# A change to a kernel

A Trainium2 kernel in Tile for eight cores. Each change is traced through the code before it is run; then its result is given, and at the end why.

## The inputs

From the reference program:

~~~python
kernel_name = 'mk_recurrent_d1_jaxref_r8_7c90e2'
~~~

The reference program's inputs, by name, type and shape, before any split over the cores:

~~~text
L0_attn_x: bfloat16 [4, 1024, 256]
L0_attn_q_w: bfloat16 [256, 256]
L0_attn_q_b: bfloat16 [256]
L0_attn_k_w: bfloat16 [256, 256]
L0_attn_k_b: bfloat16 [256]
L0_attn_v_w: bfloat16 [256, 256]
L0_attn_v_b: bfloat16 [256]
L0_attn_o_w: bfloat16 [256, 256]
L0_attn_o_b: bfloat16 [256]
L0_ffn_gate_w: bfloat16 [256, 8]
L0_ffn_fc1_w: bfloat16 [8, 256, 256]
L0_ffn_fc1_b: bfloat16 [8, 256]
L0_ffn_fc2_w: bfloat16 [8, 256, 256]
L0_ffn_fc2_b: bfloat16 [8, 256]
L0_ffn_alpha: bfloat16 [8]
~~~

## The kernel

This version passes the check below.

~~~python
from contextlib import ExitStack
import concourse.bass as bass
from concourse import mybir
F32 = mybir.dt.float32
BF16 = mybir.dt.bfloat16
U32 = mybir.dt.uint32
ACTF = mybir.ActivationFunctionType
ALU = mybir.AluOpType
ENG = mybir.EngineType
SHIFT = 38.0
EPS = 1e-5
def input_shard_spec():
    return {"L0_attn_x": (("core_a", "core_b"), None, None)}
def kernel(tc, ins, outs):
    nc = tc.nc
    out = outs[0]
    x = ins["L0_attn_x"]
    with ExitStack() as st:
        st.enter_context(nc.allow_low_precision(reason="bf16 operands, fp32 accumulation"))
        st.enter_context(nc.allow_non_contiguous_dma(reason="small bias loads"))
        sb = st.enter_context(tc.sbuf_pool(name="sb", bufs=1))
        wk = st.enter_context(tc.sbuf_pool(name="wk", bufs=2))
        pb = st.enter_context(tc.sbuf_pool(name="pb", bufs=3))
        big = st.enter_context(tc.psum_pool(name="big", bufs=3))
        sm = st.enter_context(tc.psum_pool(name="sm", bufs=1))
        dram = st.enter_context(tc.tile_pool(name="dr", bufs=1, space=bass.MemoryType.DRAM))
        xr = x[0].rearrange("(j p) d -> p j d", p=128)
        xa = sb.tile([128, 8, 256], BF16, name="xa")
        for t in range(4):
            js = slice(2 * t, 2 * t + 2)
            (nc.sync if t % 2 == 0 else nc.scalar).dma_start(out=xa[:, js, :], in_=xr[:, js, :])
        wnat = {}
        for i, n in enumerate(("q", "k", "v", "o")):
            wnat[n] = sb.tile([128, 2, 256], BF16, name=f"w{n}n")
        def load_w(eng, n):
            eng.dma_start(
                out=wnat[n][:],
                in_=ins[f"L0_attn_{n}_w"][:, :].rearrange("(c p) d -> p c d", p=128),
            )
        load_w(nc.sync, "q")
        load_w(nc.scalar, "k")
        qrow = sb.tile([1, 4, 4, 32], BF16, name="qrow")
        krow = sb.tile([1, 4, 4, 32], BF16, name="krow")
        kraw = sb.tile([1, 4, 4, 16], BF16, name="kraw")
        nc.vector.memset(qrow[:], 0.0)
        nc.vector.memset(krow[:], 0.0)
        nc.vector.memset(qrow[:, :, :, 0:1], 1.0)
        nc.vector.memset(krow[:, :, :, 17:18], 1.0)
        nc.gpsimd.dma_start(
            out=qrow[:, :, :, 1:17],
            in_=ins["L0_attn_q_b"][:].rearrange("(o t g d) -> o t g d", o=1, t=4, g=4),
        )
        nc.gpsimd.dma_start(
            out=kraw[:], in_=ins["L0_attn_k_b"][:].rearrange("(o t g d) -> o t g d", o=1, t=4, g=4)
        )
        load_w(nc.sync, "v")
        gwt = sb.tile([128, 2, 8], BF16, name="gwt")
        nc.scalar.dma_start(
            out=gwt[:], in_=ins["L0_ffn_gate_w"][:, :].rearrange("(c p) e -> p c e", p=128)
        )
        every = sb.tile([128, 4, 8, 256], BF16, name="every")
        cc = st.enter_context(
            tc.collective(replica_groups=[list(range(8))], shared_outs=[every[:]], sems=4)
        )
        pid = nc.partition_id()
        h = pid % 2
        xo = sb.tile([128, 4, 256], BF16, name="xo")
        xor = x[0].rearrange("(t p h) d -> h p t d", t=4, p=128, h=2)
        nc.scalar.dma_start(out=xo[:], in_=xor[bass.ds(h, 1)][0])
        f1 = sb.tile([128, 8, 2, 256], BF16, name="f1")
        f2 = sb.tile([128, 8, 2, 256], BF16, name="f2")
        for e in range(0, 8, 2):
            nc.sync.dma_start(
                out=f1[:, e : e + 2],
                in_=ins["L0_ffn_fc1_w"][e : e + 2].rearrange("e (c p) i -> p e c i", p=128),
            )
        fb1 = sb.tile([128, 8, 2], BF16, name="fb1")
        nc.sync.dma_start(
            out=fb1[:], in_=ins["L0_ffn_fc1_b"][:, :].rearrange("e (c p) -> p e c", p=128)
        )
        alp = sb.tile([128, 8], BF16, name="alp")
        nc.sync.dma_start(out=alp[:], in_=ins["L0_ffn_alpha"][:].partition_broadcast(128))
        vbb = sb.tile([128, 256], BF16, name="vbb")
        nc.scalar.dma_start(out=vbb[:], in_=ins["L0_attn_v_b"][:].partition_broadcast(128))
        load_w(nc.sync, "o")
        for e in range(0, 8, 4):
            nc.sync.dma_start(
                out=f2[:, e : e + 4],
                in_=ins["L0_ffn_fc2_w"][e : e + 4].rearrange("e (c p) i -> p e c i", p=128),
            )
        jlo = sb.tile([128, 128], F32, name="jlo")
        nc.gpsimd.iota(jlo[:, 0:64], [[2, 64]], base=0, channel_multiplier=0,
                       allow_small_or_imprecise_dtypes=True)
        nc.gpsimd.iota(jlo[:, 64:128], [[2, 64]], base=1, channel_multiplier=0,
                       allow_small_or_imprecise_dtypes=True)
        pidx = sb.tile([128, 1], F32, name="pidx")
        nc.gpsimd.iota(pidx[:], [[0, 1]], base=0, channel_multiplier=1,
                       allow_small_or_imprecise_dtypes=True)
        irow = sb.tile([1, 128], F32, name="irow")
        nc.gpsimd.iota(irow[:], [[2, 128]], base=0, channel_multiplier=0,
                       allow_small_or_imprecise_dtypes=True)
        idc = sb.tile([128, 128], F32, name="idc")
        nc.gpsimd.iota(idc[:], [[1, 128]], base=0, channel_multiplier=0,
                       allow_small_or_imprecise_dtypes=True)
        ident = sb.tile([128, 128], BF16, name="ident")
        nc.vector.tensor_scalar(out=ident[:], in0=idc[:], scalar1=pidx[:], scalar2=None,
                                op0=ALU.is_equal)
        hsrc = sb.tile([128, 2], F32, name="hsrc")
        nc.vector.memset(hsrc[:, 0:1], 0.0)
        nc.vector.memset(hsrc[:, 1:2], 1.0)
        hv = sb.tile([128, 1], F32, name="hv")
        nc.vector.tensor_copy(out=hv[:], in_=hsrc[:, bass.ds(h, 1)])
        nc.vector.tensor_scalar(out=jlo[:, 0:64], in0=jlo[:, 0:64], scalar1=hv[:], scalar2=None,
                                op0=ALU.add)
        nc.vector.tensor_scalar(out=jlo[:, 64:128], in0=jlo[:, 64:128], scalar1=hv[:],
                                scalar2=None, op0=ALU.subtract)
        perm = sb.tile([128, 128], BF16, name="perm")
        nc.vector.tensor_scalar(out=perm[:], in0=jlo[:], scalar1=pidx[:], scalar2=None,
                                op0=ALU.is_equal)
        one1 = sb.tile([1, 128], BF16, name="one1")
        nc.vector.memset(one1[:], 1.0)
        e17r = sb.tile([1, 4, 32], BF16, name="e17r")
        e0r = sb.tile([1, 4, 32], BF16, name="e0r")
        nc.vector.memset(e17r[:], 0.0)
        nc.vector.memset(e17r[:, :, 17:18], 1.0)
        nc.vector.memset(e0r[:], 0.0)
        nc.vector.memset(e0r[:, :, 0:1], -1.0)
        jrow16 = sb.tile([1, 128], BF16, name="jrow16")
        irow16 = sb.tile([1, 128], BF16, name="irow16")
        nc.vector.tensor_copy(out=jrow16[:], in_=jlo[0:1, :])
        nc.vector.tensor_scalar(out=irow16[:], in0=irow[:], scalar1=hv[0:1, :], scalar2=None,
                                op0=ALU.add)
        nc.vector.tensor_scalar(out=krow[:, :, :, 1:17], in0=kraw[:], scalar1=0.25, scalar2=None,
                                op0=ALU.mult)
        thr = sb.tile([128, 1], F32, name="thr")
        for g in range(4):
            nc.gpsimd.iota(thr[32 * g : 32 * g + 32, :], [[0, 1]], base=0, channel_multiplier=4,
                           allow_small_or_imprecise_dtypes=True)
        mhalf = sb.tile([128, 4], F32, name="mhalf")
        nc.vector.memset(mhalf[:], -0.5)
        mA = sb.tile([128, 2, 128], BF16, name="mA")
        mB = sb.tile([128, 2, 64], BF16, name="mB")
        def mask_consts():
            for b in range(2):
                thb = sb.tile([128, 1], F32, name=f"thb{b}")
                nc.vector.tensor_scalar(out=thb[:], in0=thr[:], scalar1=2.0 * b, scalar2=hv[:],
                                        op0=ALU.add, op1=ALU.add)
                nc.vector.tensor_scalar(out=mB[:, b, :], in0=jlo[:, 0:64], scalar1=thb[:],
                                        scalar2=None, op0=ALU.is_equal)
                nc.vector.tensor_scalar(out=mA[:, b, :], in0=jlo[:], scalar1=thb[:],
                                        scalar2=-1.0e30, op0=ALU.is_gt, op1=ALU.mult)
        par = sb.tile([128, 8], F32, name="par")
        nc.gpsimd.iota(par[:], [[1, 8]], base=0, channel_multiplier=0,
                       allow_small_or_imprecise_dtypes=True)
        wqT = sb.tile([128, 2, 16, 32], BF16, name="wqT")
        wkT = sb.tile([128, 2, 16, 32], BF16, name="wkT")
        nc.gpsimd.memset(wqT[:], 0.0)
        nc.gpsimd.memset(wkT[:], 0.0)
        VA = sb.tile([128, 8, 16, 17], BF16, name="VA")
        nc.gpsimd.memset(VA[:, :, :, 0:1], 1.0)
        ones = sb.tile([128, 128], BF16, name="ones")
        nc.gpsimd.memset(ones[:], 1.0)
        cmb = sb.tile([128, 4, 32], BF16, name="cmb")
        nc.gpsimd.memset(cmb[:], 0.0)
        cT = sb.tile([128, 4, 128], BF16, name="cT")
        nc.gpsimd.memset(cT[:], 0.0)
        fb2 = sb.tile([128, 256], BF16, name="fb2")
        nc.gpsimd.memset(fb2[:], 0.0)
        nc.gpsimd.dma_start(out=fb2[0:8, :], in_=ins["L0_ffn_fc2_b"][:, :])
        obr = sb.tile([128, 256], BF16, name="obr")
        nc.gpsimd.memset(obr[:], 0.0)
        nc.gpsimd.dma_start(out=obr[0:1, :], in_=ins["L0_attn_o_b"][:].partition_broadcast(1))
        PO = [sb.tile([128, 4, 4, 128], BF16, name=f"po{i}") for i in range(2)]
        for p_ in PO:
            nc.gpsimd.memset(p_[:], 0.0)
        st.enter_context(tc.manual_schedule(engines={ENG.PE, ENG.Activation}))
        CQ = sb.tile([128, 4, 128], F32, name="CQ")
        CK = sb.tile([128, 4, 128], F32, name="CK")
        def cq_ck():
            cp = big.tile([128, 2, 4, 128], F32, name="big", tag="big")
            for T in range(4):
                nc.tensor.matmul(out=cp[:, 0, T, :], lhsT=qrow[:, T].rearrange("o g d -> o (g d)"),
                                 rhs=one1[:], start=True, stop=False)
                nc.tensor.matmul(out=cp[:, 0, T, :], lhsT=e17r[:].rearrange("o g d -> o (g d)"),
                                 rhs=jrow16[:], start=False, stop=True)
                nc.tensor.matmul(out=cp[:, 1, T, :], lhsT=krow[:, T].rearrange("o g d -> o (g d)"),
                                 rhs=one1[:], start=True, stop=False)
                nc.tensor.matmul(out=cp[:, 1, T, :], lhsT=e0r[:].rearrange("o g d -> o (g d)"),
                                 rhs=irow16[:], start=False, stop=True)
            nc.scalar.activation(out=CQ[:], in_=cp[:, 0], func=ACTF.Copy)
            nc.scalar.activation(out=CK[:], in_=cp[:, 1], func=ACTF.Copy)
        wvT = sb.tile([128, 2, 256], BF16, name="wvT")
        woT = sb.tile([128, 2, 256], BF16, name="woT")
        def wtrans(n):
            ps = sm.tile([128, 2, 256], BF16, name="mm", tag="mm")
            for oc in range(2):
                for kc in range(2):
                    nc.tensor.transpose(
                        out=ps[:, kc, oc * 128 : (oc + 1) * 128],
                        in_=wnat[n][:, oc, kc * 128 : (kc + 1) * 128],
                        identity=ident[:],
                    )
            if n in "qk":
                nc.scalar.activation(
                    out=(wqT if n == "q" else wkT)[:, :, :, 1:17],
                    in_=ps[:].rearrange("p c (h d) -> p c h d", d=16),
                    func=ACTF.Copy, scale=1.0 if n == "q" else 0.25,
                )
            else:
                nc.scalar.activation(out=(wvT if n == "v" else woT)[:], in_=ps[:], func=ACTF.Copy)
        xn = sb.tile([128, 8, 256], BF16, name="xn")
        xnT = sb.tile([128, 2, 8, 128], BF16, name="xnT")
        QT = sb.tile([128, 4, 8, 128], BF16, name="QT")
        KT = sb.tile([128, 4, 4, 128], BF16, name="KT")
        def ln(t):
            st6 = wk.tile([128, 2, 6], F32, name="st6")
            mv = wk.tile([128, 2, 2], F32, name="mv")
            rs = wk.tile([128, 2], F32, name="rs")
            for i in range(2):
                nc.vector.bn_stats(out=st6[:, i, :], in_=xa[:, 2 * t + i, :])
                nc.vector.bn_aggr(out=mv[:, i, :], in_=st6[:, i, :])
            nc.vector.tensor_scalar(out=rs[:], in0=mv[:, :, 1], scalar1=EPS, scalar2=None,
                                    op0=ALU.add)
            nc.gpsimd.tensor_tensor(out=rs[:], in0=rs[:], in1=mhalf[:, 0:2], op=ALU.pow)
            for i in range(2):
                nc.vector.tensor_scalar(
                    out=xn[:, 2 * t + i, :], in0=xa[:, 2 * t + i, :], scalar1=mv[:, i, 0:1],
                    scalar2=rs[:, i : i + 1], op0=ALU.subtract, op1=ALU.mult,
                )
        def trans(t):
            ps = big.tile([128, 2, 2, 128], F32, name="big", tag="big")
            for kc in range(2):
                for i in range(2):
                    nc.tensor.matmul(
                        out=ps[:, kc, i, :], lhsT=xn[:, 2 * t + i, kc * 128 : (kc + 1) * 128],
                        rhs=perm[:], start=True, stop=True,
                    )
            nc.scalar.activation(out=xnT[:, :, 2 * t : 2 * t + 2, :], in_=ps[:], func=ACTF.Copy)
        def qkv(t):
            qp = big.tile([128, 4, 256], F32, name="big", tag="big")
            for T in range(4):
                for kc in range(2):
                    nc.tensor.matmul(
                        out=qp[:, T, :], lhsT=wqT[:, kc, 4 * T : 4 * T + 4, :],
                        rhs=xnT[:, kc, 2 * t : 2 * t + 2, :], start=kc == 0, stop=kc == 1,
                    )
            nc.vector.tensor_tensor(
                out=QT[:, :, 2 * t : 2 * t + 2, :],
                in0=qp[:].rearrange("p t (j c) -> p t j c", j=2),
                in1=CQ[:].unsqueeze(2).to_broadcast([128, 4, 2, 128]), op=ALU.add,
            )
            kv = big.tile([128, 2, 512], F32, name="big", tag="big")
            kp = kv[:, 0].rearrange("p (t c) -> p t c", t=4)
            for T in range(4):
                for kc in range(2):
                    nc.tensor.matmul(
                        out=kp[:, T, :], lhsT=wkT[:, kc, 4 * T : 4 * T + 4, :],
                        rhs=xnT[:, kc, 2 * t : 2 * t + 2, 0:64], start=kc == 0, stop=kc == 1,
                    )
            vp = kv[:, 1].rearrange("p (j c) -> p j c", j=2)
            for i in range(2):
                for kc in range(2):
                    nc.tensor.matmul(
                        out=vp[:, i, :], lhsT=xnT[:, kc, 2 * t + i, :], rhs=wvT[:, kc, :],
                        start=kc == 0, stop=kc == 1,
                    )
            nc.vector.tensor_tensor(out=KT[:, :, t, :], in0=kp, in1=CK[:], op=ALU.add)
            nc.vector.tensor_tensor(
                out=VA[:, 2 * t : 2 * t + 2, :, 1:17],
                in0=vp.rearrange("p j (h d) -> p j h d", d=16),
                in1=vbb[:].rearrange("p (h d) -> p h d", d=16).unsqueeze(1).to_broadcast(
                    [128, 2, 16, 16]),
                op=ALU.add,
            )
        xoT = sb.tile([128, 2, 512], BF16, name="xoT")
        G = sb.tile([128, 8, 512], BF16, name="G")
        fb1f = sb.tile([128, 8, 2], F32, name="fb1f")
        def router_pe():
            ps = big.tile([128, 2, 512], F32, name="big", tag="big")
            for kc in range(2):
                for J in range(8):
                    nc.tensor.matmul(
                        out=ps[:, kc, 64 * J : 64 * J + 64],
                        lhsT=xa[:, J, kc * 128 : (kc + 1) * 128], rhs=perm[:, 0:64],
                        start=True, stop=True)
            nc.scalar.activation(out=xoT[:], in_=ps[:], func=ACTF.Copy)
            lgp = sm.tile([128, 5, 8], F32, name="mm", tag="mm")
            for t in range(4):
                for kc in range(2):
                    nc.tensor.matmul(out=lgp[:, t, :], lhsT=xoT[:, kc, 128 * t : 128 * t + 128],
                                     rhs=gwt[:, kc, :], start=kc == 0, stop=kc == 1)
            for kc in range(2):
                nc.tensor.matmul(out=lgp[:, 4, :], lhsT=ones[:], rhs=gwt[:, kc, :],
                                 start=kc == 0, stop=kc == 1)
            return lgp
        def router_dve(lgp):
            nc.vector.tensor_copy(out=fb1f[:], in_=fb1[:])
            st2 = sb.tile([128, 4, 6], F32, name="st2")
            mv2 = sb.tile([128, 4, 2], F32, name="mv2")
            rs2 = sb.tile([128, 4], F32, name="rs2")
            for t in range(4):
                nc.vector.bn_stats(out=st2[:, t, :], in_=xo[:, t, :])
                nc.vector.bn_aggr(out=mv2[:, t, :], in_=st2[:, t, :])
            nc.vector.tensor_scalar(out=rs2[:], in0=mv2[:, :, 1], scalar1=EPS, scalar2=None,
                                    op0=ALU.add)
            nc.gpsimd.tensor_tensor(out=rs2[:], in0=rs2[:], in1=mhalf[:], op=ALU.pow)
            gs = sb.tile([128, 8], F32, name="gs")
            nc.vector.tensor_copy(out=gs[:], in_=lgp[:, 4, :])
            lg = sb.tile([128, 4, 8], F32, name="lg")
            nmg = sb.tile([128, 4, 8], F32, name="nmg")
            bc = [128, 4, 8]
            nc.vector.tensor_tensor(out=nmg[:], in0=gs[:].unsqueeze(1).to_broadcast(bc),
                                    in1=mv2[:, :, 0:1].to_broadcast(bc), op=ALU.mult)
            nc.vector.tensor_tensor(out=lg[:], in0=lgp[:, 0:4, :], in1=nmg[:], op=ALU.subtract)
            nc.vector.tensor_tensor(out=lg[:], in0=lg[:],
                                    in1=rs2[:].unsqueeze(2).to_broadcast(bc), op=ALU.mult)
            mx = sb.tile([128, 4, 8], F32, name="mx")
            mi = sb.tile([128, 4, 8], U32, name="mi")
            for t in range(4):
                nc.vector.max(out=mx[:, t, :], in_=lg[:, t, :])
                nc.vector.max_index(out=mi[:, t, :], in_max=mx[:, t, :], in_values=lg[:, t, :])
            mif = sb.tile([128, 4, 2], F32, name="mif")
            nc.vector.tensor_copy(out=mif[:], in_=mi[:, :, 0:2])
            dl = sb.tile([128, 4], F32, name="dl")
            ex = sb.tile([128, 4], F32, name="ex")
            w12 = sb.tile([128, 4, 2], F32, name="w12")
            nc.vector.tensor_tensor(out=dl[:], in0=mx[:, :, 1], in1=mx[:, :, 0], op=ALU.subtract)
            nc.scalar.activation(out=ex[:], in_=dl[:], func=ACTF.Exp)
            nc.vector.tensor_scalar(out=dl[:], in0=ex[:], scalar1=1.0, scalar2=None, op0=ALU.add)
            nc.vector.reciprocal(out=w12[:, :, 0], in_=dl[:])
            nc.vector.tensor_tensor(out=w12[:, :, 1], in0=ex[:], in1=w12[:, :, 0], op=ALU.mult)
            oh = sb.tile([128, 4, 2, 8], F32, name="oh")
            bc4 = [128, 4, 2, 8]
            nc.vector.tensor_tensor(
                out=oh[:], in0=par[:].unsqueeze(1).unsqueeze(1).to_broadcast(bc4),
                in1=mif[:].unsqueeze(3).to_broadcast(bc4), op=ALU.is_equal)
            nc.vector.tensor_tensor(out=oh[:], in0=oh[:],
                                    in1=w12[:].unsqueeze(3).to_broadcast(bc4), op=ALU.mult)
            nc.vector.tensor_tensor(out=lg[:], in0=oh[:, :, 0, :], in1=oh[:, :, 1, :], op=ALU.add)
            nc.vector.tensor_tensor(out=cmb[:, :, 0:8], in0=lg[:],
                                    in1=alp[:].unsqueeze(1).to_broadcast(bc), op=ALU.mult)
        def router_out():
            cps = sm.tile([32, 4, 128], BF16, name="mm", tag="mm")
            for t in range(4):
                nc.tensor.transpose(out=cps[:, t, :], in_=cmb[:, t, :], identity=ident[:])
            nc.vector.tensor_copy(out=cT[0:32], in_=cps[:])
            cd = dram.tile([8, 512], BF16, name="cd")
            nc.sync.dma_start(out=cd[:], in_=cT[0:8].rearrange("p t c -> p (t c)"))
            for e in range(0, 8, 4):
                nc.sync.dma_start(out=G[:, e : e + 4], in_=cd[e : e + 4, :].partition_broadcast(128))
        hT = sb.tile([128, 8, 2, 512], BF16, name="hT")
        def ffn1(e):
            hp = big.tile([128, 2, 512], F32, name="big", tag="big")
            for ic in range(2):
                for kc in range(2):
                    nc.tensor.matmul(
                        out=hp[:, ic, :], lhsT=f1[:, e, kc, ic * 128 : (ic + 1) * 128],
                        rhs=xnT[:, kc, :, 0:64], start=kc == 0, stop=kc == 1,
                    )
            for ic in range(2):
                nc.scalar.activation(out=hT[:, e, ic, :], in_=hp[:, ic, :], func=ACTF.Gelu,
                                     bias=fb1f[:, e, ic : ic + 1])
            nc.vector.tensor_tensor(
                out=hT[:, e], in0=hT[:, e], in1=G[:, e].unsqueeze(1).to_broadcast([128, 2, 512]),
                op=ALU.mult)
        gt = sb.tile([128, 4, 256], F32, name="gt")
        def ffn2(t):
            box = {}
            def first():
                box["fp"] = sm.tile([128, 256], F32, name="mm", tag="mm")
                nc.tensor.matmul(out=box["fp"][:], lhsT=cT[:, t, :], rhs=fb2[:], start=True,
                                 stop=False)
            def mid(e, ic):
                nc.tensor.matmul(
                    out=box["fp"][:], lhsT=hT[:, e, ic, 128 * t : 128 * t + 128],
                    rhs=f2[:, e, ic, :], start=False, stop=e == 7 and ic == 1)
            def last():
                th = wk.tile([128, 256], F32, name="th")
                nc.scalar.activation(out=th[:], in_=box["fp"][:], func=ACTF.Tanh, scale=0.5)
                nc.vector.scalar_tensor_tensor(out=gt[:, t, :], in0=th[:], scalar=1.0,
                                               in1=box["fp"][:], op0=ALU.add, op1=ALU.mult)
            l = [first]
            for e in range(8):
                for ic in range(2):
                    l.append(lambda e=e, ic=ic: mid(e, ic))
            l.append(last)
            return l
        oaccs = {}
        Ps = {}
        aTs = {}
        def qk_exp(t, J):
            imm = float(128 * J - 256 * t) - SHIFT
            odd = J == 2 * t + 1
            w = 64 if odd else 128
            lo = 128 - w
            P = PO[t % 2] if odd else pb.tile([128, 4, 4, 128], BF16, name="P")
            Ps[t, J] = P
            for gp in range(2):
                s = big.tile([128, 2, 512], F32, name="big", tag="big")
                for T in range(4):
                    for g2 in range(2):
                        g = 2 * gp + g2
                        nc.tensor.matmul(
                            out=s[:, g2, T * w : T * w + w],
                            lhsT=QT[32 * g : 32 * g + 32, T, J, :],
                            rhs=KT[32 * g : 32 * g + 32, T, t, lo:128],
                            start=T == 0, stop=T == 3 and J < 2 * t,
                            tile_position=(32 * g, 0), skip_group_check=True,
                        )
                if J >= 2 * t:
                    for b in range(2):
                        for g2 in range(2):
                            g = 2 * gp + g2
                            nc.tensor.matmul(
                                out=s[:, g2, 0 : 4 * w].rearrange(
                                    "p (t c) -> p t c", t=4)[:, :, 0:64],
                                lhsT=mA[32 * g : 32 * g + 32, b, :],
                                rhs=mB[32 * g : 32 * g + 32, b, :].unsqueeze(1).to_broadcast(
                                    [32, 4, 64]),
                                start=False, stop=b == 1,
                                tile_position=(32 * g, 0), skip_group_check=True,
                            )
                nc.scalar.activation(
                    out=P[:, 2 * gp : 2 * gp + 2, :, lo:128],
                    in_=s[:, :, 0 : 4 * w].rearrange("p g (t c) -> p g t c", t=4),
                    func=ACTF.Exp, bias=imm)
        def pv(t, J):
            if J == 0:
                oaccs[t] = sm.tile([128, 16, 17], F32, name="oacc", tag="oacc")
            P = Ps.pop((t, J))
            for T in range(4):
                for g in range(4):
                    hd = 4 * T + g
                    nc.tensor.matmul(
                        out=oaccs[t][:, hd, :], lhsT=P[:, g, T, :], rhs=VA[:, J, hd, :],
                        start=J == 0 and hd == 0, stop=J == 2 * t + 1, skip_group_check=True)
        def norm(t):
            oacc = oaccs[t]
            rc = wk.tile([128, 16, 1], F32, name="rc")
            nc.vector.reciprocal(out=rc[:], in_=oacc[:, :, 0:1])
            at = wk.tile([128, 16, 16], BF16, name="at")
            nc.vector.tensor_tensor(out=at[:], in0=oacc[:, :, 1:17],
                                    in1=rc[:].to_broadcast([128, 16, 16]), op=ALU.mult)
            return at
        def trans_o(t, at):
            aps = sm.tile([128, 2, 128], BF16, name="mm", tag="mm")
            atf = at[:].rearrange("p h d -> p (h d)")
            for kc in range(2):
                nc.tensor.transpose(out=aps[:, kc, :], in_=atf[:, kc * 128 : (kc + 1) * 128],
                                    identity=ident[:])
            aTs[t] = sb.tile([128, 2, 128], BF16, name=f"aT{t}")
            nc.vector.tensor_copy(out=aTs[t][:], in_=aps[:])
        def final(t):
            sp = sm.tile([128, 256], F32, name="mm", tag="mm")
            nc.tensor.matmul(out=sp[:], lhsT=onr[:], rhs=obr[:], start=True, stop=False)
            for kc in range(2):
                nc.tensor.matmul(out=sp[:], lhsT=aTs[t][:, kc, :], rhs=woT[:, kc, :], start=False,
                                 stop=kc == 1)
            v = wk.tile([128, 256], F32, name="v")
            nc.vector.scalar_tensor_tensor(out=v[:], in0=gt[:, t, :], scalar=0.5, in1=sp[:],
                                           op0=ALU.mult, op1=ALU.mult)
            ot = sb.tile([128, 256], BF16, name=f"ot{t}")
            nc.vector.tensor_tensor(out=ot[:], in0=v[:], in1=xo[:, t, :], op=ALU.add)
            n = cc.remote_dma_broadcast_einops(every[:, t], ot[:], remote_sem=cc.sems[t],
                                               repeat="R p f -> S p R f")
            cc.wait_inc(cc.sems[t], n, acquire=[every[:, t]])
            orr = out[:, :, :].rearrange("b (t p h) d -> t p b (h d)", t=4, p=128, h=2)
            nc.sync.dma_start(out=orr[t], in_=every[:, t].rearrange("p (b h) d -> p b (h d)", h=2))
        onr = ones
        ln(0)
        wtrans("q")
        trans(0)
        wtrans("k")
        ln(1)
        cq_ck()
        wtrans("v")
        trans(1)
        qkv(0)
        ln(2)
        mask_consts()
        qk_exp(0, 0)
        ln(3)
        trans(2)
        trans(3)
        qk_exp(0, 1)
        pv(0, 0)
        lgp = router_pe()
        router_dve(lgp)
        qkv(1)
        pv(0, 1)
        at = norm(0)
        router_out()
        qk_exp(1, 0)
        trans_o(0, at)
        qkv(2)
        qk_exp(1, 1)
        pv(1, 0)
        wtrans("o")
        qk_exp(1, 2)
        pv(1, 1)
        qkv(3)
        qk_exp(1, 3)
        pv(1, 2)
        ffn1(0)
        pv(1, 3)
        at = norm(1)
        for e in range(1, 8):
            ffn1(e)
            if e == 1:
                trans_o(1, at)
        units = [(2, J) for J in range(6)] + [(3, J) for J in range(8)]
        fill = ffn2(0)
        fill.append(lambda: final(0))
        fill += ffn2(1)
        fill.append(lambda: final(1))
        fill += ffn2(2)
        fill3 = ffn2(3)
        prev = None
        box = {}
        for k, (t, J) in enumerate(units):
            qk_exp(t, J)
            if prev is not None:
                pv(*prev)
                if prev == (2, 5):
                    box["at"] = norm(2)
            take = 7 if k < 2 else 9
            if k == 8:
                while fill:
                    fill.pop(0)()
                trans_o(2, box["at"])
            elif k == 9:
                final(2)
                fill = fill3
            for _ in range(min(take if t < 3 else 5, len(fill))):
                fill.pop(0)()
            prev = (t, J)
        pv(*prev)
        at = norm(3)
        while fill:
            fill.pop(0)()
        trans_o(3, at)
        final(3)
~~~

## The check

Each version is built for the chip and then run in the instruction-level simulator with its race detector on. The run must end, and the outputs must be finite and agree with the reference within bounds. A version can fail by a data race, a semaphore race, a deadlock, NaN or inf, wrong values, a read of memory that it has not written, or a refusal by the build. The simulator fills memory that was never written with NaN and refuses most reads of bytes that still belong to an earlier tile. Tile gives a tile its slot at its first write; tiles of one tag take their slots in the order in which the code first writes them, while other ready work may be reordered; a deadlock over slots is found when the kernel is built.

## Change 1, to the kernel above

~~~diff
--- before.py
+++ after.py
@@ -24,6 +24,8 @@
         big = st.enter_context(tc.psum_pool(name="big", bufs=3))
         sm = st.enter_context(tc.psum_pool(name="sm", bufs=1))
         dram = st.enter_context(tc.tile_pool(name="dr", bufs=1, space=bass.MemoryType.DRAM))
+        st.enter_context(tc.manual_schedule(
+            engines={ENG.PE, ENG.Activation, ENG.DVE, ENG.Pool}))
         xr = x[0].rearrange("(j p) d -> p j d", p=128)
         xa = sb.tile([128, 8, 256], BF16, name="xa")
         for t in range(4):
@@ -88,58 +90,67 @@
                 out=f2[:, e : e + 4],
                 in_=ins["L0_ffn_fc2_w"][e : e + 4].rearrange("e (c p) i -> p e c i", p=128),
             )
+        def iota(ap, pat, base=0, cm=0):
+            nc.gpsimd.iota(ap, pat, base=base, channel_multiplier=cm,
+                           allow_small_or_imprecise_dtypes=True)
+        pidx = sb.tile([128, 1], F32, name="pidx")
+        idc = sb.tile([128, 128], F32, name="idc")
         jlo = sb.tile([128, 128], F32, name="jlo")
-        nc.gpsimd.iota(jlo[:, 0:64], [[2, 64]], base=0, channel_multiplier=0,
-                       allow_small_or_imprecise_dtypes=True)
-        nc.gpsimd.iota(jlo[:, 64:128], [[2, 64]], base=1, channel_multiplier=0,
-                       allow_small_or_imprecise_dtypes=True)
-        pidx = sb.tile([128, 1], F32, name="pidx")
-        nc.gpsimd.iota(pidx[:], [[0, 1]], base=0, channel_multiplier=1,
-                       allow_small_or_imprecise_dtypes=True)
         irow = sb.tile([1, 128], F32, name="irow")
-        nc.gpsimd.iota(irow[:], [[2, 128]], base=0, channel_multiplier=0,
-                       allow_small_or_imprecise_dtypes=True)
-        idc = sb.tile([128, 128], F32, name="idc")
-        nc.gpsimd.iota(idc[:], [[1, 128]], base=0, channel_multiplier=0,
-                       allow_small_or_imprecise_dtypes=True)
+        thr = sb.tile([128, 1], F32, name="thr")
+        par = sb.tile([128, 8], F32, name="par")
+        mhalf = sb.tile([128, 4], F32, name="mhalf")
+        hsrc = sb.tile([128, 2], F32, name="hsrc")
+        wqT = sb.tile([128, 2, 16, 32], BF16, name="wqT")
+        wkT = sb.tile([128, 2, 16, 32], BF16, name="wkT")
+        VA = sb.tile([128, 8, 16, 17], BF16, name="VA")
+        ones = sb.tile([128, 128], BF16, name="ones")
+        cmb = sb.tile([128, 4, 32], BF16, name="cmb")
+        cT = sb.tile([128, 4, 128], BF16, name="cT")
+        fb2 = sb.tile([128, 256], BF16, name="fb2")
+        obr = sb.tile([128, 256], BF16, name="obr")
+        PO = [sb.tile([128, 4, 4, 128], BF16, name=f"po{i}") for i in range(2)]
+        one1 = sb.tile([1, 128], BF16, name="one1")
+        e17r = sb.tile([1, 4, 32], BF16, name="e17r")
+        e0r = sb.tile([1, 4, 32], BF16, name="e0r")
         ident = sb.tile([128, 128], BF16, name="ident")
+        hv = sb.tile([128, 1], F32, name="hv")
+        perm = sb.tile([128, 128], BF16, name="perm")
+        jrow16 = sb.tile([1, 128], BF16, name="jrow16")
+        irow16 = sb.tile([1, 128], BF16, name="irow16")
+        mA = sb.tile([128, 2, 128], BF16, name="mA")
+        mB = sb.tile([128, 2, 64], BF16, name="mB")
+        iota(pidx[:], [[0, 1]], cm=1)
+        iota(idc[:], [[1, 128]])
+        iota(jlo[:, 0:64], [[2, 64]])
+        iota(jlo[:, 64:128], [[2, 64]], base=1)
+        nc.vector.memset(hsrc[:, 0:1], 0.0)
+        nc.vector.memset(hsrc[:, 1:2], 1.0)
+        nc.vector.memset(mhalf[:], -0.5)
+        nc.vector.memset(wqT[:], 0.0)
         nc.vector.tensor_scalar(out=ident[:], in0=idc[:], scalar1=pidx[:], scalar2=None,
                                 op0=ALU.is_equal)
-        hsrc = sb.tile([128, 2], F32, name="hsrc")
-        nc.vector.memset(hsrc[:, 0:1], 0.0)
-        nc.vector.memset(hsrc[:, 1:2], 1.0)
-        hv = sb.tile([128, 1], F32, name="hv")
-        nc.vector.tensor_copy(out=hv[:], in_=hsrc[:, bass.ds(h, 1)])
-        nc.vector.tensor_scalar(out=jlo[:, 0:64], in0=jlo[:, 0:64], scalar1=hv[:], scalar2=None,
-                                op0=ALU.add)
-        nc.vector.tensor_scalar(out=jlo[:, 64:128], in0=jlo[:, 64:128], scalar1=hv[:],
-                                scalar2=None, op0=ALU.subtract)
-        perm = sb.tile([128, 128], BF16, name="perm")
-        nc.vector.tensor_scalar(out=perm[:], in0=jlo[:], scalar1=pidx[:], scalar2=None,
-                                op0=ALU.is_equal)
-        one1 = sb.tile([1, 128], BF16, name="one1")
-        nc.vector.memset(one1[:], 1.0)
-        e17r = sb.tile([1, 4, 32], BF16, name="e17r")
-        e0r = sb.tile([1, 4, 32], BF16, name="e0r")
-        nc.vector.memset(e17r[:], 0.0)
-        nc.vector.memset(e17r[:, :, 17:18], 1.0)
-        nc.vector.memset(e0r[:], 0.0)
-        nc.vector.memset(e0r[:, :, 0:1], -1.0)
-        jrow16 = sb.tile([1, 128], BF16, name="jrow16")
-        irow16 = sb.tile([1, 128], BF16, name="irow16")
-        nc.vector.tensor_copy(out=jrow16[:], in_=jlo[0:1, :])
-        nc.vector.tensor_scalar(out=irow16[:], in0=irow[:], scalar1=hv[0:1, :], scalar2=None,
-                                op0=ALU.add)
-        nc.vector.tensor_scalar(out=krow[:, :, :, 1:17], in0=kraw[:], scalar1=0.25, scalar2=None,
-                                op0=ALU.mult)
-        thr = sb.tile([128, 1], F32, name="thr")
-        for g in range(4):
-            nc.gpsimd.iota(thr[32 * g : 32 * g + 32, :], [[0, 1]], base=0, channel_multiplier=4,
-                           allow_small_or_imprecise_dtypes=True)
-        mhalf = sb.tile([128, 4], F32, name="mhalf")
-        nc.vector.memset(mhalf[:], -0.5)
-        mA = sb.tile([128, 2, 128], BF16, name="mA")
-        mB = sb.tile([128, 2, 64], BF16, name="mB")
+        nc.gpsimd.memset(wkT[:], 0.0)
+        nc.gpsimd.memset(one1[:], 1.0)
+        nc.gpsimd.memset(e17r[:], 0.0)
+        nc.gpsimd.memset(e17r[:, :, 17:18], 1.0)
+        nc.gpsimd.memset(e0r[:], 0.0)
+        nc.gpsimd.memset(e0r[:, :, 0:1], -1.0)
+        iota(irow[:], [[2, 128]])
+        def c_perm():
+            nc.vector.tensor_copy(out=hv[:], in_=hsrc[:, bass.ds(h, 1)])
+            nc.vector.tensor_scalar(out=jlo[:, 0:64], in0=jlo[:, 0:64], scalar1=hv[:],
+                                    scalar2=None, op0=ALU.add)
+            nc.vector.tensor_scalar(out=jlo[:, 64:128], in0=jlo[:, 64:128], scalar1=hv[:],
+                                    scalar2=None, op0=ALU.subtract)
+            nc.vector.tensor_scalar(out=perm[:], in0=jlo[:], scalar1=pidx[:], scalar2=None,
+                                    op0=ALU.is_equal)
+        def c_rows():
+            nc.vector.tensor_copy(out=jrow16[:], in_=jlo[0:1, :])
+            nc.vector.tensor_scalar(out=irow16[:], in0=irow[:], scalar1=hv[0:1, :], scalar2=None,
+                                    op0=ALU.add)
+            nc.vector.tensor_scalar(out=krow[:, :, :, 1:17], in0=kraw[:], scalar1=0.25,
+                                    scalar2=None, op0=ALU.mult)
         def mask_consts():
             for b in range(2):
                 thb = sb.tile([128, 1], F32, name=f"thb{b}")
@@ -149,31 +160,22 @@
                                         scalar2=None, op0=ALU.is_equal)
                 nc.vector.tensor_scalar(out=mA[:, b, :], in0=jlo[:], scalar1=thb[:],
                                         scalar2=-1.0e30, op0=ALU.is_gt, op1=ALU.mult)
-        par = sb.tile([128, 8], F32, name="par")
-        nc.gpsimd.iota(par[:], [[1, 8]], base=0, channel_multiplier=0,
-                       allow_small_or_imprecise_dtypes=True)
-        wqT = sb.tile([128, 2, 16, 32], BF16, name="wqT")
-        wkT = sb.tile([128, 2, 16, 32], BF16, name="wkT")
-        nc.gpsimd.memset(wqT[:], 0.0)
-        nc.gpsimd.memset(wkT[:], 0.0)
-        VA = sb.tile([128, 8, 16, 17], BF16, name="VA")
-        nc.gpsimd.memset(VA[:, :, :, 0:1], 1.0)
-        ones = sb.tile([128, 128], BF16, name="ones")
-        nc.gpsimd.memset(ones[:], 1.0)
-        cmb = sb.tile([128, 4, 32], BF16, name="cmb")
-        nc.gpsimd.memset(cmb[:], 0.0)
-        cT = sb.tile([128, 4, 128], BF16, name="cT")
-        nc.gpsimd.memset(cT[:], 0.0)
-        fb2 = sb.tile([128, 256], BF16, name="fb2")
-        nc.gpsimd.memset(fb2[:], 0.0)
-        nc.gpsimd.dma_start(out=fb2[0:8, :], in_=ins["L0_ffn_fc2_b"][:, :])
-        obr = sb.tile([128, 256], BF16, name="obr")
-        nc.gpsimd.memset(obr[:], 0.0)
-        nc.gpsimd.dma_start(out=obr[0:1, :], in_=ins["L0_attn_o_b"][:].partition_broadcast(1))
-        PO = [sb.tile([128, 4, 4, 128], BF16, name=f"po{i}") for i in range(2)]
-        for p_ in PO:
-            nc.gpsimd.memset(p_[:], 0.0)
-        st.enter_context(tc.manual_schedule(engines={ENG.PE, ENG.Activation}))
+        def pool1():
+            for g in range(4):
+                iota(thr[32 * g : 32 * g + 32, :], [[0, 1]], cm=4)
+            nc.gpsimd.memset(VA[:, :, :, 0:1], 1.0)
+        def pool2():
+            nc.gpsimd.memset(PO[0][:, :, :, 0:64], 0.0)
+            nc.gpsimd.memset(ones[:], 1.0)
+            iota(par[:], [[1, 8]])
+        def pool3():
+            nc.gpsimd.memset(cmb[:], 0.0)
+            nc.gpsimd.memset(cT[:], 0.0)
+            nc.gpsimd.memset(fb2[:], 0.0)
+            nc.gpsimd.dma_start(out=fb2[0:8, :], in_=ins["L0_ffn_fc2_b"][:, :])
+            nc.gpsimd.memset(obr[:], 0.0)
+            nc.gpsimd.dma_start(out=obr[0:1, :], in_=ins["L0_attn_o_b"][:].partition_broadcast(1))
+            nc.gpsimd.memset(PO[1][:, :, :, 0:64], 0.0)
         CQ = sb.tile([128, 4, 128], F32, name="CQ")
         CK = sb.tile([128, 4, 128], F32, name="CK")
         def cq_ck():
@@ -212,7 +214,8 @@
         xnT = sb.tile([128, 2, 8, 128], BF16, name="xnT")
         QT = sb.tile([128, 4, 8, 128], BF16, name="QT")
         KT = sb.tile([128, 4, 4, 128], BF16, name="KT")
-        def ln(t):
+        lnb = {}
+        def ln_stats(t):
             st6 = wk.tile([128, 2, 6], F32, name="st6")
             mv = wk.tile([128, 2, 2], F32, name="mv")
             rs = wk.tile([128, 2], F32, name="rs")
@@ -222,6 +225,9 @@
             nc.vector.tensor_scalar(out=rs[:], in0=mv[:, :, 1], scalar1=EPS, scalar2=None,
                                     op0=ALU.add)
             nc.gpsimd.tensor_tensor(out=rs[:], in0=rs[:], in1=mhalf[:, 0:2], op=ALU.pow)
+            lnb[t] = (mv, rs)
+        def ln_apply(t):
+            mv, rs = lnb[t]
             for i in range(2):
                 nc.vector.tensor_scalar(
                     out=xn[:, 2 * t + i, :], in0=xa[:, 2 * t + i, :], scalar1=mv[:, i, 0:1],
@@ -236,20 +242,24 @@
                         rhs=perm[:], start=True, stop=True,
                     )
             nc.scalar.activation(out=xnT[:, :, 2 * t : 2 * t + 2, :], in_=ps[:], func=ACTF.Copy)
-        def qkv(t):
-            qp = big.tile([128, 4, 256], F32, name="big", tag="big")
+        qps = {}
+        kvs = {}
+        def q_mm(t):
+            qp = qps[t] = big.tile([128, 4, 256], F32, name="big", tag="big")
             for T in range(4):
                 for kc in range(2):
                     nc.tensor.matmul(
                         out=qp[:, T, :], lhsT=wqT[:, kc, 4 * T : 4 * T + 4, :],
                         rhs=xnT[:, kc, 2 * t : 2 * t + 2, :], start=kc == 0, stop=kc == 1,
                     )
+        def q_ev(t):
             nc.vector.tensor_tensor(
                 out=QT[:, :, 2 * t : 2 * t + 2, :],
-                in0=qp[:].rearrange("p t (j c) -> p t j c", j=2),
+                in0=qps[t][:].rearrange("p t (j c) -> p t j c", j=2),
                 in1=CQ[:].unsqueeze(2).to_broadcast([128, 4, 2, 128]), op=ALU.add,
             )
-            kv = big.tile([128, 2, 512], F32, name="big", tag="big")
+        def kv_mm(t):
+            kv = kvs[t] = big.tile([128, 2, 512], F32, name="big", tag="big")
             kp = kv[:, 0].rearrange("p (t c) -> p t c", t=4)
             for T in range(4):
                 for kc in range(2):
@@ -264,10 +274,14 @@
                         out=vp[:, i, :], lhsT=xnT[:, kc, 2 * t + i, :], rhs=wvT[:, kc, :],
                         start=kc == 0, stop=kc == 1,
                     )
-            nc.vector.tensor_tensor(out=KT[:, :, t, :], in0=kp, in1=CK[:], op=ALU.add)
+        def k_ev(t):
+            nc.vector.tensor_tensor(
+                out=KT[:, :, t, :], in0=kvs[t][:, 0].rearrange("p (t c) -> p t c", t=4),
+                in1=CK[:], op=ALU.add)
+        def v_ev(t):
             nc.vector.tensor_tensor(
                 out=VA[:, 2 * t : 2 * t + 2, :, 1:17],
-                in0=vp.rearrange("p j (h d) -> p j h d", d=16),
+                in0=kvs[t][:, 1].rearrange("p (j h d) -> p j h d", j=2, d=16),
                 in1=vbb[:].rearrange("p (h d) -> p h d", d=16).unsqueeze(1).to_broadcast(
                     [128, 2, 16, 16]),
                 op=ALU.add,
@@ -325,7 +339,11 @@
             ex = sb.tile([128, 4], F32, name="ex")
             w12 = sb.tile([128, 4, 2], F32, name="w12")
             nc.vector.tensor_tensor(out=dl[:], in0=mx[:, :, 1], in1=mx[:, :, 0], op=ALU.subtract)
-            nc.scalar.activation(out=ex[:], in_=dl[:], func=ACTF.Exp)
+            return lg, mif, dl, ex, w12, bc
+        def router_exp(r):
+            nc.scalar.activation(out=r[3][:], in_=r[2][:], func=ACTF.Exp)
+        def router_dve2(r):
+            lg, mif, dl, ex, w12, bc = r
             nc.vector.tensor_scalar(out=dl[:], in0=ex[:], scalar1=1.0, scalar2=None, op0=ALU.add)
             nc.vector.reciprocal(out=w12[:, :, 0], in_=dl[:])
             nc.vector.tensor_tensor(out=w12[:, :, 1], in0=ex[:], in1=w12[:, :, 0], op=ALU.mult)
@@ -467,47 +485,74 @@
             orr = out[:, :, :].rearrange("b (t p h) d -> t p b (h d)", t=4, p=128, h=2)
             nc.sync.dma_start(out=orr[t], in_=every[:, t].rearrange("p (b h) d -> p b (h d)", h=2))
         onr = ones
-        ln(0)
+        ln_stats(0)
+        c_perm()
+        pool1()
+        ln_apply(0)
         wtrans("q")
         trans(0)
+        ln_stats(1)
+        q_mm(0)
+        c_rows()
         wtrans("k")
-        ln(1)
         cq_ck()
         wtrans("v")
+        pool2()
+        ln_apply(1)
+        kv_mm(0)
+        q_ev(0)
         trans(1)
-        qkv(0)
-        ln(2)
+        k_ev(0)
         mask_consts()
         qk_exp(0, 0)
-        ln(3)
+        ln_stats(2)
+        v_ev(0)
+        qk_exp(0, 1)
+        ln_apply(2)
+        q_mm(1)
         trans(2)
+        pv(0, 0)
+        kv_mm(1)
+        q_ev(1)
+        ln_stats(3)
+        k_ev(1)
+        v_ev(1)
+        pool3()
+        pv(0, 1)
+        ln_apply(3)
+        at = norm(0)
+        qk_exp(1, 0)
         trans(3)
-        qk_exp(0, 1)
-        pv(0, 0)
         lgp = router_pe()
-        router_dve(lgp)
-        qkv(1)
-        pv(0, 1)
-        at = norm(0)
-        router_out()
-        qk_exp(1, 0)
-        trans_o(0, at)
-        qkv(2)
         qk_exp(1, 1)
         pv(1, 0)
-        wtrans("o")
+        rr = router_dve(lgp)
+        q_mm(2)
         qk_exp(1, 2)
+        q_ev(2)
+        trans_o(0, at)
+        router_exp(rr)
         pv(1, 1)
-        qkv(3)
+        router_dve2(rr)
+        router_out()
+        kv_mm(2)
         qk_exp(1, 3)
+        k_ev(2)
+        v_ev(2)
         pv(1, 2)
         ffn1(0)
+        q_mm(3)
         pv(1, 3)
         at = norm(1)
-        for e in range(1, 8):
+        q_ev(3)
+        ffn1(1)
+        trans_o(1, at)
+        kv_mm(3)
+        k_ev(3)
+        v_ev(3)
+        wtrans("o")
+        for e in range(2, 8):
             ffn1(e)
-            if e == 1:
-                trans_o(1, at)
         units = [(2, J) for J in range(6)] + [(3, J) for J in range(8)]
         fill = ffn2(0)
         fill.append(lambda: final(0))
~~~

### Trace

1. Hunks in order.
 - A `manual_schedule` over PE, Activation, DVE and Pool opens before the first DMA. The old one, PE and Activation only, goes.
 - Tile declarations are gathered. `wqT`'s and `mhalf`'s fills are on vector; the `one1`, `e17r` and `e0r` fills move to gpsimd. `c_perm`, `c_rows`, `pool1`, `pool2` and `pool3` defer constants, and `PO` is cleared only in columns 0:64.
 - `ln` splits into `ln_stats`/`ln_apply` through `lnb`.
 - `qkv` splits into `q_mm`, `q_ev`, `kv_mm`, `k_ev`, `v_ev` (tag `big`).
 - The router splits at its Exp.
 - The main sequence is reordered up to `units`.

2. Capacity. PSUM: `big` is 3 slots of 4 KiB, hence 6 banks; `mm` and `oacc` take one bank each; 8 in all, unchanged. SBUF tiles keep their shapes, so there is no growth.

3. Does each constant have a writer before its first read?
 - `ident` follows the iotas of `pidx` and `idc`.
 - `c_perm` writes `hv`, shifted `jlo` and `perm` before `trans(0)`. `hsrc` is filled earlier.
 - `c_rows` writes `jrow16`, `irow16` and `krow[..1:17]` before `cq_ck`. `irow` is filled on Pool before that, and `kraw` by DMA.
 - `mhalf` precedes `ln_stats(0)`.
 - `thr` and column 0 of `VA` come from `pool1`, ahead of `mask_consts` and `pv(0, 0)`.
 - `ones` and `par` come from `pool2`, ahead of `router_pe` and `router_dve2`.
 - `cmb`, `cT`, `fb2` and `obr` come from `pool3`, ahead of `router_dve2`, `router_out` and `ffn2`.
 Every name is covered.

4. Does the half memset leave unwritten columns in `PO`? For an odd unit, `w` = 64 and `lo` = 64. The two `gp` trips write `P[:, 2 * gp : 2 * gp + 2, :, lo:128]`, covering g 0..3, all T and columns 64..127. `pv` reads all 128 columns: 0..63 are zero and 64..127 are written. `PO[0]` is cleared before `qk_exp(0, 1)`, `PO[1]` before `qk_exp(1, 3)`. No later even unit writes `PO`, so the zeros last through t = 2 and 3. Covered.

5. The `ln` tags have two slots each. Stats 0 and 1 take both. Stats 2 need the slots of 0, last read in `ln_apply(0)`, earlier on DVE. Stats 3 need those of 1, last read in `ln_apply(1)`, also earlier. `lnb[t]` returns the right pair, since each apply follows its own stats.

6. The `big` slots, as A, B, C if taken in turn.
 - 1 `trans(0)` A, 2 `q_mm(0)` B, 3 `cq_ck` C.
 - 4 `kv_mm(0)` A, freed by the ACT copy of 1. 5 `trans(1)` B, freed by `q_ev(0)`, which needs `CQ` from 3. ACT produces `CQ` without PE going past 3.
 - 6 and 7 `qk_exp(0, 0)` C and A. If number 7 has to take A from `v_ev(0)`, that read is written in the code after `qk_exp(0, 0)`. Is this a cycle? DVE before `v_ev(0)` has `k_ev(0)`, `mask_consts` and `ln_stats(2)`. These need `kv_mm(0)`, `thr`, `xa` and older constants, none of them PE work from 7 onward. DVE reaches `v_ev(0)` while PE waits, so the slot is released.

7. Middle trips. 8 and 9 `qk_exp(0, 1)` B, C; 10 `q_mm(1)` A; 11 `trans(2)` B; 12 `kv_mm(1)` C; 13 and 14 `qk_exp(1, 0)` A, B, with A freed by `q_ev(1)`; 15 `trans(3)` C, freed by `v_ev(1)`; 16 the router A; 17 and 18 `qk_exp(1, 1)` B, C; 19 `q_mm(2)` A; 20 and 21 `qk_exp(1, 2)` B, C; 22 `kv_mm(2)` A, freed by `q_ev(2)`; 23 and 24 `qk_exp(1, 3)`; 25 `ffn1(0)` A, freed by `v_ev(2)`; 26 `q_mm(3)` B; 27 `ffn1(1)` C; 28 `kv_mm(3)` A, freed by Gelu. From 8 on, every releasing read stands earlier in the code than the write needing the slot, and no engine order points forward.

8. Router chain across engines. DVE runs `router_dve`, `q_ev(2)`, the `trans_o(0)` copy, then `router_dve2`. ACT reaches `router_exp` after the exps of (1, 2); PE reaches `trans_o(0)` after `qk_exp(1, 2)`. `router_dve2` waits for `ex`, and nothing ahead of `router_exp` on ACT needs `router_dve2`. The tuple is `lg, mif, dl, ex, w12, bc`, so `r[3]` is `ex` and `r[2]` is `dl`. The names match.

9. `mm` and `oacc`. `lgp` is last read in `router_dve`, ahead of `trans_o(0)`; that tile's copy is ahead of `router_out`, whose copy is ahead of `trans_o(1)`, then `wtrans("o")`. `oacc` for t = 1 begins at `pv(1, 0)`, after `norm(0)`. `pb` holds at most (1,0), (1,1) and (1,2), and `pv(1, 0)` precedes the last of them anyway. `at` is used by `trans_o(0)` before `norm(1)` rebinds it.

10. Are operands ready in the reordered attention? `qk_exp(1, 2)` reads `QT[..2]` from `q_ev(1)`, and `pv(1, 3)` reads `VA[:, 3]` from `v_ev(1)`. `qk_exp(2, J)` reads `KT[..2]` from `k_ev(2)` and `QT` up to 5 from `q_ev(2)`. `ffn1(0)` reads all of `xnT` after `trans(3)`. `woT` is written before `final(0)`. `kvs[t][:, 1]` has 512 = 2·16·16 columns, so the new rearrange gives the old view.

11. The unit loop under a fixed DVE order. The fill list has 18 + 1 + 18 + 1 + 18 = 56 entries; 14 + 36 are taken by k = 5, then 5 at k = 6 and the last one at k = 7. `norm(2)` comes at k = 6, before `pv(3, 0)` at k = 7 needs `oacc`. `trans_o(2)` at k = 8 meets an empty list, so no `fp` holds `mm`; `final(2)` precedes `fill3`. No cycle.

12. New engine placement. The moved gpsimd fills touch SBUF only, in line with the Trainium skill's statement that GpSimd cannot reach PSUM. Repeated fills such as `e17r` overlap on one tile, an overlap that Tile's dependency tracking orders. The `qrow` DMA on Pool waits for a DVE memset that stands first on DVE.

13. `tc.collective` is now entered and left inside the manual schedule, and which engine carries its waits is not printed. Every core issues `final(0)` to `final(3)` in the same order, and by then Pool has no other compute left, so the printed lines show no cross-core cycle.

14. Weighing: no fault was found. The riskiest new access is the second score tile of `qk_exp(0, 0)` if it reuses the slot of `kvs[0]`; `v_ev(0)`, which DVE reaches independently, closes it. The narrowed `PO` memset is closed by the `lo:128` write. What remains open is the builder's handling of the collective under the wider manual schedule. The forecast is a pass.

Verdict before the run: it passes the check (chance of passing: 82 in 100).

### Result

The version passed the check.

## Why change 1 passed

A near version deadlocked:

~~~text
concourse.bass_interp.DeadlockException: Deadlock detected!
Tile mm_588 (needed by I-589, InstMatmult from kernel.py::463) is waiting for a slot of tag 'mm' (without tag= or offset=, a tile's tag is its name) of pool 'sm' (bufs=1); all of that tag's slots are held by mm_539.
If the tiles on a line above must be live at the same time, raise bufs= for their tag or give some of them another tag.
Core 0, ins I-590, InstMatmult from kernel.py::463 deadlocked waiting for instruction I-589, InstMatmult from kernel.py::463 to start in instruction I-590
[cut]
~~~

From that version to this one:

~~~diff
--- before.py
+++ after.py
@@ -340,5 +340,9 @@
             w12 = sb.tile([128, 4, 2], F32, name="w12")
             nc.vector.tensor_tensor(out=dl[:], in0=mx[:, :, 1], in1=mx[:, :, 0], op=ALU.subtract)
-            nc.scalar.activation(out=ex[:], in_=dl[:], func=ACTF.Exp)
+            return lg, mif, dl, ex, w12, bc
+        def router_exp(r):
+            nc.scalar.activation(out=r[3][:], in_=r[2][:], func=ACTF.Exp)
+        def router_dve2(r):
+            lg, mif, dl, ex, w12, bc = r
             nc.vector.tensor_scalar(out=dl[:], in0=ex[:], scalar1=1.0, scalar2=None, op0=ALU.add)
             nc.vector.reciprocal(out=w12[:, :, 0], in_=dl[:])
@@ -523,10 +527,12 @@
         qk_exp(1, 1)
         pv(1, 0)
-        trans_o(0, at)
+        rr = router_dve(lgp)
         q_mm(2)
-        router_dve(lgp)
         qk_exp(1, 2)
         q_ev(2)
+        trans_o(0, at)
+        router_exp(rr)
         pv(1, 1)
+        router_dve2(rr)
         router_out()
         kv_mm(2)
~~~

The easiest break was the one-slot tag `mm` of pool `sm` under the new fixed order of the DVE stream. `lgp` holds that slot until its last read, `in0=lgp[:, 0:4, :]` in `router_dve`. `trans_o(0, at)` takes the next `mm` tile and ends with a DVE copy of it. In this version `rr = router_dve(lgp)` stands before `trans_o(0, at)`, so DVE frees the slot first.

The near version had `trans_o(0, at)` ahead of `router_dve(lgp)`. There the transposes wait for the slot of `lgp`, the copy `nc.vector.tensor_copy(out=aTs[t][:], in_=aps[:])` waits for the transposes, and the reads of `lgp` stand behind that copy. The message says mm_588 waits for a slot held by mm_539. Counted from the hunk headers, its line 463 is the `nc.tensor.transpose` of `trans_o`, so mm_588 is `aps`; the `mm` tile that the code writes just before it is `lgp`, so mm_539 is `lgp`. The deciding rule comes from message and code: with bufs=1, a tile waits until the holder's last reader has run, and that reader must not stand, on a manually ordered engine, behind an instruction that waits for the new tile. In the original kernel DVE was not manually scheduled, and `router_dve(lgp)` also stood before `trans_o(0, at)`.

The split of the Exp is not what breaks this cycle.

On a chip. No chip run of this version is shown, and a pass in the simulator leaves that open.

The trace in hindsight. The forecast was right. No conclusion that the forecast rests on is false. One clause of step 10 is too wide: `ffn1(0)` does not read all of `xnT`, since its `rhs=xnT[:, kc, :, 0:64]` takes half the columns of each of the eight blocks; nothing turns on it, because it still needs `trans(3)`. Step 9 decided it: "`lgp` is last read in `router_dve`, ahead of `trans_o(0)`" is the order whose reverse deadlocked. Step 8 gives the DVE order that goes with it. Recounted: 18 + 1 + 18 + 1 + 18 = 56 fill entries, with 14 + 36 + 5 + 1 taken by k = 7; the numbering from 1 to 28 also holds. Step 13 rested on lines not printed, the engine that carries the collective's waits; `cc.wait_inc` without `block_collective=True` holds no engine, and the pass settles the doubt for the checker. The ranking put the second score tile of `qk_exp(0, 0)` first as the riskiest access; the run of the near version shows the `mm` order as another that could break.

To carry over. When an engine is put under a manual schedule, check for each one-slot PSUM tag that the holder's last read stands before that engine's evacuation of the next tile of the tag.
